# A change to a kernel

A Trainium2 kernel in Tile. Each change is traced through the code before it is run; then its result is given, and at the end why.

## The inputs

From the reference program:

~~~python
kernel_name = 'mk_decoder_postln_d1_seqx_r4_9b2fac'
~~~

The reference program's inputs, by name, type and shape:

~~~text
x: float32 [4, 512, 512]
ctx_1024: float32 [4, 512, 256]
L0_attn_Wc: float32 [512, 256]
L0_attn_bc: float32 [256]
L0_attn_Wq: float32 [256, 256]
L0_attn_bq: float32 [256]
L0_attn_Wk: float32 [256, 256]
L0_attn_bk: float32 [256]
L0_attn_Wv: float32 [256, 256]
L0_attn_bv: float32 [256]
L0_attn_rel_bias: float32 [257]
L0_attn_Wd: float32 [256, 512]
L0_attn_bd: float32 [512]
L0_xattn_in_proj_w: float32 [512, 256]
L0_xattn_conv_w: float32 [512, 4]
L0_xattn_conv_b: float32 [512]
L0_xattn_x_proj_w: float32 [48, 512]
L0_xattn_dt_proj_w: float32 [512, 16]
L0_xattn_dt_proj_b: float32 [512]
L0_xattn_A_log: float32 [512, 16]
L0_xattn_D: float32 [512]
L0_ffn_W_g: float32 [2048, 512]
L0_ffn_W_u: float32 [2048, 512]
L0_ffn_W_d: float32 [512, 2048]
~~~

## The kernel

This version passes the check below. Lines that stand in the diff are not repeated here, as marked.

~~~python
from contextlib import ExitStack
import concourse.bass as bass
import concourse.tile as tile
from concourse import mybir
from concourse.bass import ts
# ... lines 6 to 12 stand in the diff
P = 128
B = 4
# ... lines 15 to 21 stand in the diff
DM = 256
DI = 512
NE = DI // P
# ... lines 25 to 33 stand in the diff
@with_exitstack
def decoder_layer_kernel(
# ... lines 36 to 41 stand in the diff
    relb: bass.AP,
    wc: bass.AP,
    wq: bass.AP,
    wk: bass.AP,
    wv: bass.AP,
    wd: bass.AP,
    inT: bass.AP,
    xpT: bass.AP,
    dtT: bass.AP,
    wgT: bass.AP,
    wuT: bass.AP,
    wdT: bass.AP,
    out: bass.AP,
# ... lines 55 to 70 stand in the diff
    make_identity(nc, ident)
    identb = keep.tile([P, P], BF16, tag="identb", name="identb")
    nc.vector.tensor_copy(identb, ident)
    ones = keep.tile([P, P], F32, tag="ones", name="ones")
    nc.gpsimd.memset(ones, 1.0)
# ... lines 76 to 87 stand in the diff
        nc.scalar.activation(rs, rs, AF.Sqrt)
        nc.vector.reciprocal(rs, rs)
# ... lines 90 to 162 stand in the diff
                row[:, :HC].rearrange("p (h d) -> p h d", d=DH),
# ... lines 164 to 187 stand in the diff
            nc.vector.tensor_reduce(top, sc, AX.X, ALU.max)
            nc.gpsimd.tensor_tensor(sc, sc, top.unsqueeze(2).to_broadcast([P, HEADS, P]), ALU.subtract)
# ... lines 190 to 201 stand in the diff
            den = small.tile([P, HEADS, 1], F32, tag="den", name=f"den_{n}")
# ... lines 203 to 420 stand in the diff
    from concourse.bass_utils import run_bass_kernel_spmd
    a = {k: np.asarray(v) for k, v in inputs.items()}
    def at(name):
        return a["L0_attn_" + name]
    def xa(name):
        return a["L0_xattn_" + name]
    def columns(v, n):
        return v.reshape(-1, P, n).transpose(1, 0, 2).reshape(P, -1)
    vectors = [
        (at("bc"), 1),
        (at("bq"), 1),
        (at("bk"), 1),
        (xa("conv_w"), DC),
        (xa("conv_b"), 1),
        (xa("dt_proj_b"), 1),
        (xa("D"), 1),
        (xa("A_log"), DS),
    ]
# ... lines 439 to 444 stand in the diff
        "relb": at("rel_bias")[pos[None, :] - pos[:, None] + P],
        "wc": at("Wc"),
        "wq": at("Wq"),
        "wk": at("Wk"),
        "wv": at("Wv"),
        "wd": at("Wd"),
        "inT": xa("in_proj_w").T,
        "xpT": xa("x_proj_w").T,
        "dtT": xa("dt_proj_w").T,
        "wgT": a["L0_ffn_W_g"].T,
        "wuT": a["L0_ffn_W_u"].T,
        "wdT": a["L0_ffn_W_d"].T,
    }
    arrays = {f"in_{k}_dram": np.ascontiguousarray(v) for k, v in arrays.items()}
    nc = bacc.Bacc("TRN2", target_bir_lowering=False, num_devices=1)
    args = [
        nc.dram_tensor(k, v.shape, mybir.dt.from_np(v.dtype), kind="ExternalInput").ap() for k, v in arrays.items()
    ]
    args.append(nc.dram_tensor("out_0_dram", (B * S, H), F32, kind="ExternalOutput").ap())
    with tile.TileContext(nc) as tc:
        decoder_layer_kernel(tc, *args)
    r = run_bass_kernel_spmd(nc, [arrays], core_ids=[0])
    return r.results[0]["out_0_dram"].reshape(B, S, H)
~~~

## The check

Each version is built for the chip and then run in the instruction-level simulator with its race detector on. The run must end, and the outputs must be finite and agree with the reference within bounds. A version can fail by a data race, a semaphore race, a deadlock, NaN or inf, wrong values, a read of memory that it has not written, or a refusal by the build. The simulator fills memory that was never written with NaN and refuses most reads of bytes that still belong to an earlier tile. Tile gives a tile its slot at its first write; tiles of one tag take their slots in the order in which the code first writes them, while other ready work may be reordered; a deadlock over slots is found when the kernel is built.

## Change 1, to the kernel above

~~~diff
--- before.py
+++ after.py
@@ -6,7 +6,9 @@
 from concourse.masks import make_identity
 from concourse._compat import with_exitstack
 F32 = mybir.dt.float32
+F32R = mybir.dt.float32r
 BF16 = mybir.dt.bfloat16
+F8 = mybir.dt.float8e4
 AF = mybir.ActivationFunctionType
 ALU = mybir.AluOpType
 AX = mybir.AxisListType
@@ -15,7 +17,9 @@
 S = 512
 H = 512
 NT = S // P
+NC = H // P
 HC = 256
+NM = HC // P
 HEADS = 16
 DH = 16
 HPC = P // DH
@@ -25,9 +29,10 @@
 DS = 16
 DC = 4
 DR = 16
-NG = 2
+XD = DR + 2 * DS
 FF = 2048
 NF = FF // P
+HS = S // 2
 ROUND = 1.5 * 2.0**23
 C_BC, C_BQ, C_BK, C_CW, C_CB, C_DTB, C_D, C_AL = 0, 2, 4, 6, 22, 26, 30, 34
 N_COLS = 98
@@ -36,6 +41,7 @@
     ctx: ExitStack,
     tc: tile.TileContext,
     x: bass.AP,
+    xT: bass.AP,
     hidT: bass.AP,
     cols: bass.AP,
     rows: bass.AP,
@@ -55,16 +61,11 @@
 ):
     nc = tc.nc
     keep = ctx.enter_context(tc.tile_pool(name="keep", bufs=1, side="left"))
-    small = ctx.enter_context(tc.tile_pool(name="small", bufs=3, side="left"))
+    small = ctx.enter_context(tc.tile_pool(name="small", bufs=4, side="left"))
     psum = ctx.enter_context(tc.tile_pool(name="psum", bufs=4, space=bass.MemoryType.PSUM))
     dram = ctx.enter_context(tc.tile_pool(name="dram", bufs=2, space=bass.MemoryType.DRAM))
-    def bank(tag, name, dtype=F32):
-        return psum.tile([P, 512], dtype, tag=tag, name=name)
-    xs = [[keep.tile([P, H], F32, tag=f"x{b}_{t}", name=f"x{b}_{t}") for t in range(NT)] for b in range(B)]
-    def load_x(b):
-        for t in range(NT):
-            nc.sync.dma_start(out=xs[b][t], in_=x[ts(b * NT + t, P), :])
-    load_x(0)
+    def bank(name, dtype=F32):
+        return psum.tile([P, 512], dtype, tag="mm", name=name)
     col = keep.tile([P, N_COLS], F32, tag="col", name="col")
     nc.scalar.dma_start(out=col, in_=cols)
     ident = keep.tile([P, P], F32, tag="ident", name="ident")
@@ -76,12 +77,16 @@
     a_neg = keep.tile([P, NE * DS], F32, tag="a_neg", name="a_neg")
     nc.scalar.activation(a_neg, col[:, C_AL : C_AL + NE * DS], AF.Exp)
     nc.vector.tensor_scalar_mul(a_neg, a_neg, -1.0)
-    def moments(tiles, eps, what):
-        n = len(tiles)
+    bq_s = keep.tile([P, NM], F32, tag="bq_s", name="bq_s")
+    nc.vector.tensor_scalar_mul(bq_s, col[:, C_BQ : C_BQ + NM], DH**-0.5)
+    def col_at(c0, e):
+        return col[:, c0 + e : c0 + e + 1]
+    def moments(v, eps, what):
+        n = v.shape[1]
         mv = small.tile([P, n, 2], F32, tag="mv", name=f"mv_{what}")
-        for i, v in enumerate(tiles):
+        for i in range(n):
             st = small.tile([P, 6], F32, tag="st", name=f"st_{what}_{i}")
-            nc.vector.bn_stats(st, v)
+            nc.vector.bn_stats(st, v[:, i, :])
             nc.vector.bn_aggr(mv[:, i, :], st)
         rs = small.tile([P, n], F32, tag="rs", name=f"rs_{what}")
         nc.vector.tensor_scalar_add(rs, mv[:, :, 1], eps)
@@ -90,73 +95,190 @@
         return mv, rs
     def normalize(dst, src, mv, rs, i):
         nc.vector.tensor_scalar(dst, src, mv[:, i, 0:1], rs[:, i : i + 1], ALU.subtract, ALU.mult)
-    ssm_stack = ExitStack()
-    mw = ssm_stack.enter_context(tc.tile_pool(name="mw", bufs=1, side="right"))
-    mp = ssm_stack.enter_context(tc.tile_pool(name="mp", bufs=2, side="right"))
+    mw = ctx.enter_context(tc.tile_pool(name="mw", bufs=1, side="right"))
+    mp = ctx.enter_context(tc.tile_pool(name="mp", bufs=2, side="right"))
+    in_s = mw.tile([P, DM // P, DI], F32, tag="in_s", name="in_s")
+    nc.sync.dma_start(out=in_s, in_=inT.rearrange("(c p) n -> p c n", p=P))
+    xp_s = mw.tile([P, NE, XD], F32, tag="xp_s", name="xp_s")
+    nc.sync.dma_start(out=xp_s, in_=xpT.rearrange("(c p) n -> p c n", p=P))
+    dt_s = mw.tile([DR, DI], F32, tag="dt_s", name="dt_s")
+    nc.sync.dma_start(out=dt_s, in_=dtT)
+    x1d = [dram.tile([P, NT, H], F32, tag=f"x1d{b}", name=f"x1d{b}", bufs=1) for b in range(B)]
+    x2d = [dram.tile([P, NT, H], F32, tag=f"x2d{b}", name=f"x2d{b}", bufs=1) for b in range(B)]
+    ssm_state = {}
+    def ssm_inputs(b):
+        hT = mp.tile([P, DM // P, S], F32, tag="ex", name=f"hT{b}", bufs=1)
+        nc.sync.dma_start(out=hT, in_=hidT[b].rearrange("(c p) n -> p c n", p=P))
+        u = mp.tile([P, NE, S], F32, tag="u", name=f"u{b}", bufs=1)
+        xz = mp.tile([P, NE, DC - 1 + S], F32, tag="ln", name=f"xz{b}", bufs=1)
+        nc.gpsimd.memset(xz[:, :, : DC - 1], 0.0)
+        for e in range(NE):
+            pi = bank(f"in_ps{b}_{e}")
+            for c in range(DM // P):
+                nc.tensor.matmul(
+                    pi, lhsT=in_s[:, c, ts(e, P)], rhs=hT[:, c, :], start=(c == 0), stop=(c == DM // P - 1)
+                )
+            nc.scalar.copy(xz[:, e, DC - 1 :], pi)
+            w0 = C_CW + e * DC
+            nc.scalar.activation(
+                u[:, e, :], pi, AF.Identity, scale=col[:, w0 + DC - 1 : w0 + DC], bias=col_at(C_CB, e)
+            )
+            for k in range(DC - 1):
+                nc.vector.scalar_tensor_tensor(
+                    u[:, e, :], xz[:, e, k : k + S], col[:, w0 + k : w0 + k + 1], u[:, e, :], ALU.mult, ALU.add
+                )
+            yield
+        nc.scalar.activation(u, u, AF.Silu)
+        px = bank(f"xd_ps{b}")
+        for e in range(NE):
+            nc.tensor.matmul(px[:XD, :], lhsT=xp_s[:, e, :], rhs=u[:, e, :], start=(e == 0), stop=(e == NE - 1))
+        xd = mp.tile([XD, S], F32, tag="xd", name=f"xd{b}", bufs=1)
+        nc.scalar.copy(xd, px[:XD, :])
+        bd_ = dram.tile([DS, S], F32, tag="bcd", name=f"bcd{b}")
+        nc.sync.dma_start(out=bd_, in_=xd[DR : DR + DS, :])
+        pt = bank(f"xdT_ps{b}")
+        for t in range(NT):
+            nc.tensor.transpose(pt[:, t * XD : (t + 1) * XD], xd[:, ts(t, P)], ident[:XD, :XD])
+        xdT = mp.tile([P, NT, XD], F32, tag="xdT", name=f"xdT{b}")
+        nc.scalar.copy(xdT.rearrange("p t k -> p (t k)"), pt[:, : NT * XD])
+        yield
+        ex = mp.tile([P, NE, S], F32, tag="ex", name=f"ex{b}", bufs=1)
+        ln = mp.tile([P, NE, S], F32, tag="ln", name=f"ln{b}", bufs=1)
+        delta = mp.tile([P, NE, S], F32, tag="delta", name=f"delta{b}")
+        for e in range(NE):
+            pd = bank(f"dt_ps{b}_{e}")
+            nc.tensor.matmul(pd, lhsT=dt_s[:, ts(e, P)], rhs=xd[:DR, :], start=True, stop=True)
+            nc.scalar.activation(ex[:, e, :], pd, AF.Abs, bias=col_at(C_DTB, e))
+            nc.vector.tensor_scalar(delta[:, e, :], pd, col_at(C_DTB, e), 0.0, ALU.add, ALU.max)
+        nc.scalar.activation(ex, ex, AF.Exp, scale=-1.0)
+        nc.scalar.activation(ln, ex, AF.Ln, bias=1.0)
+        yield
+        du = mp.tile([P, NE, S], F32, tag="du", name=f"du{b}")
+        for e in range(NE):
+            nc.gpsimd.tensor_tensor(delta[:, e, :], delta[:, e, :], ln[:, e, :], ALU.add)
+            nc.gpsimd.tensor_scalar(ln[:, e, :], ex[:, e, :], 1.0, -1.0, ALU.add, ALU.add)
+            nc.gpsimd.tensor_tensor(ln[:, e, :], ex[:, e, :], ln[:, e, :], ALU.subtract)
+            nc.gpsimd.tensor_tensor(delta[:, e, :], delta[:, e, :], ln[:, e, :], ALU.add)
+            nc.gpsimd.tensor_tensor(du[:, e, :], delta[:, e, :], u[:, e, :], ALU.mult)
+            nc.scalar.activation(u[:, e, :], u[:, e, :], AF.Copy, scale=col_at(C_D, e))
+            yield
+        acc = mp.tile([P, NT, DI], F32, tag="acc", name=f"acc{b}")
+        for t in range(NT):
+            pt = bank(f"DuT_ps{b}_{t}")
+            for e in range(NE):
+                nc.tensor.transpose(pt[:, ts(e, P)], u[:, e, ts(t, P)], ident)
+            nc.scalar.copy(acc[:, t, :], pt)
+        ssm_state[b] = (delta, du, acc, xdT, bd_)
+        yield
+    def ssm_steps(b):
+        delta, du, acc, xdT, bd_ = ssm_state[b]
+        for n in range(DS):
+            bb = mp.tile([P, S], F32, tag="bb", name=f"bb{b}_{n}", bufs=3)
+            nc.sync.dma_start(out=bb, in_=bd_[n : n + 1, :].to_broadcast([P, S]))
+            sts = []
+            for g in range(NE // 2):
+                st = mp.tile([P, 2, S], F32, tag="state", name=f"state{b}_{n}_{g}", bufs=4)
+                nc.gpsimd.tensor_tensor(
+                    st, du[:, 2 * g : 2 * g + 2, :], bb.unsqueeze(1).to_broadcast([P, 2, S]), ALU.mult
+                )
+                for j in range(2):
+                    e = 2 * g + j
+                    da = psum.tile([P, S], F32, tag="da", name=f"da{b}_{n}_{e}", bufs=2)
+                    a = e * DS + n
+                    nc.scalar.activation(da, delta[:, e, :], AF.Exp, scale=a_neg[:, a : a + 1])
+                    nc.vector.tensor_tensor_scan(st[:, j, :], da, st[:, j, :], 0.0, ALU.mult, ALU.add)
+                    sts.append(st[:, j, :])
+            for t in range(NT):
+                pt = psum.tile([P, DI], F32, tag="sT", name=f"sT{b}_{n}_{t}", bufs=2)
+                for e in range(NE):
+                    nc.tensor.transpose(pt[:, ts(e, P)], sts[e][:, ts(t, P)], ident)
+                nc.vector.scalar_tensor_tensor(
+                    acc[:, t, :],
+                    pt,
+                    xdT[:, t, DR + DS + n : DR + DS + n + 1],
+                    acc[:, t, :],
+                    ALU.mult,
+                    ALU.add,
+                )
+            yield
+    def ssm_gate(b):
+        acc = ssm_state[b][2]
+        xs = mp.tile([P, NT, H], F32, tag="xg", name=f"xg{b}", bufs=1)
+        nc.sync.dma_start(out=xs, in_=x1d[b])
+        z = mp.tile([P, NE, S], F32, tag="ln", name=f"z{b}", bufs=1)
+        nc.scalar.activation(z, xs, AF.Silu)
+        for t in range(NT):
+            pt = bank(f"zT_ps{b}_{t}")
+            for e in range(NE):
+                nc.tensor.transpose(pt[:, ts(e, P)], z[:, e, ts(t, P)], ident)
+            nc.vector.tensor_tensor(acc[:, t, :], acc[:, t, :], pt, ALU.mult)
+            nc.gpsimd.tensor_tensor(xs[:, t, :], xs[:, t, :], acc[:, t, :], ALU.add)
+        mv, rs2 = moments(xs, 1e-5, f"m{b}")
+        for t in range(NT):
+            normalize(xs[:, t, :], xs[:, t, :], mv, rs2, t)
+        nc.sync.dma_start(out=x2d[b], in_=xs)
+        yield
     attn_stack = ExitStack()
-    aw = attn_stack.enter_context(tc.tile_pool(name="aw", bufs=1, side="left"))
-    ap = attn_stack.enter_context(tc.tile_pool(name="ap", bufs=2, side="left"))
-    wc_s = aw.tile([P, H // P, HC], F32, tag="wc", name="wc_s")
-    nc.scalar.dma_start(out=wc_s, in_=wc.rearrange("(c p) n -> p c n", p=P))
-    wqkv = []
-    for name, w in (("q", wq), ("k", wk), ("v", wv)):
-        w_s = aw.tile([P, HC // P, HC], F32, tag=f"w{name}", name=f"w{name}_s")
-        nc.scalar.dma_start(out=w_s, in_=w.rearrange("(c p) n -> p c n", p=P))
-        wqkv.append(w_s)
-    wq_s, wk_s, wv_s = wqkv
-    wd_s = aw.tile([P, HC // P, H], F32, tag="wd", name="wd_s")
-    nc.scalar.dma_start(out=wd_s, in_=wd.rearrange("(c p) n -> p c n", p=P))
-    row = aw.tile([P, HC + H], F32, tag="row", name="row")
-    nc.scalar.dma_start(out=row, in_=rows.to_broadcast([P, HC + H]))
-    bias = aw.tile([P, P], F32, tag="bias", name="bias")
-    nc.scalar.dma_start(out=bias, in_=relb)
-    own = aw.tile([P, HPC], F32, tag="own", name="own")
-    nc.gpsimd.memset(own, 1.0)
-    nc.gpsimd.affine_select(
-        out=own, in_=own, pattern=[[-DH, HPC]], compare_op=ALU.is_ge, fill=0.0, base=0, channel_multiplier=1
-    )
-    nc.gpsimd.affine_select(
-        out=own, in_=own, pattern=[[DH, HPC]], compare_op=ALU.is_ge, fill=0.0, base=DH - 1, channel_multiplier=-1
-    )
-    def attention(b):
-        xT = aw.tile([P, H // P, S], F32, tag="xT", name=f"xT{b}")
-        for c in range(H // P):
-            pt = bank("mm", f"xT_ps{b}_{c}")
-            for t in range(NT):
-                nc.tensor.transpose(pt[:, ts(t, P)], xs[b][t][:, ts(c, P)], ident)
-            nc.scalar.copy(xT[:, c, :], pt)
-        for t in range(NT):
-            nc.gpsimd.tensor_tensor(xs[b][t], xs[b][t], row[:, HC:], ALU.add)
-        cT = aw.tile([P, HC // P, S], F32, tag="cT", name=f"cT{b}")
-        for m in range(HC // P):
-            pc = bank("mm", f"c_ps{b}_{m}")
-            for c in range(H // P):
-                nc.tensor.matmul(
-                    pc, lhsT=wc_s[:, c, ts(m, P)], rhs=xT[:, c, :], start=(c == 0), stop=(c == H // P - 1)
-                )
-            nc.vector.tensor_scalar_add(cT[:, m, :], pc, col[:, C_BC + m : C_BC + m + 1])
-        qT = aw.tile([P, HC // P, S], F32, tag="qT", name=f"qT{b}")
-        kT = aw.tile([P, HC // P, S], F32, tag="kT", name=f"kT{b}")
-        for dst, w_s, c0, scale in ((qT, wq_s, C_BQ, DH**-0.5), (kT, wk_s, C_BK, 1.0)):
-            for m in range(HC // P):
-                pq = bank("mm", f"qk_ps{b}_{c0}_{m}")
-                for c in range(HC // P):
+    def attn_setup():
+        aw = attn_stack.enter_context(tc.tile_pool(name="aw", bufs=1, side="left"))
+        ap = attn_stack.enter_context(tc.tile_pool(name="ap", bufs=2, side="left"))
+        ws = {}
+        ws["c"] = aw.tile([P, NC, HC], F32, tag="wc", name="wc_s")
+        nc.scalar.dma_start(out=ws["c"], in_=wc.rearrange("(c p) n -> p c n", p=P))
+        for name, w in (("q", wq), ("k", wk), ("v", wv)):
+            ws[name] = aw.tile([P, NM, HC], F32, tag=f"w{name}", name=f"w{name}_s")
+            nc.scalar.dma_start(out=ws[name], in_=w.rearrange("(c p) n -> p c n", p=P))
+        ws["d"] = aw.tile([P, NM, H], F32, tag="wd", name="wd_s")
+        nc.scalar.dma_start(out=ws["d"], in_=wd.rearrange("(c p) n -> p c n", p=P))
+        ws["row"] = aw.tile([P, HC + H], F32, tag="row", name="row")
+        nc.scalar.dma_start(out=ws["row"], in_=rows.to_broadcast([P, HC + H]))
+        ws["bias"] = aw.tile([P, P], F32, tag="bias", name="bias")
+        nc.scalar.dma_start(out=ws["bias"], in_=relb)
+        own = aw.tile([P, HPC], F32, tag="own", name="own")
+        nc.gpsimd.memset(own, 1.0)
+        nc.gpsimd.affine_select(
+            out=own, in_=own, pattern=[[-DH, HPC]], compare_op=ALU.is_ge, fill=0.0, base=0, channel_multiplier=1
+        )
+        nc.gpsimd.affine_select(
+            out=own, in_=own, pattern=[[DH, HPC]], compare_op=ALU.is_ge, fill=0.0, base=DH - 1, channel_multiplier=-1
+        )
+        ws["own"] = own
+        return aw, ap, ws
+    def attention(b, aw, ap, ws):
+        xt = aw.tile([P, NC, S], F32, tag="xT", name=f"xT{b}")
+        nc.sync.dma_start(out=xt, in_=xT[b].rearrange("(c p) n -> p c n", p=P))
+        xs = aw.tile([P, NT, H], F32, tag="xa", name=f"xa{b}")
+        nc.sync.dma_start(out=xs, in_=x[b * S : (b + 1) * S, :].rearrange("(t p) n -> p t n", p=P))
+        row = ws["row"]
+        cT = aw.tile([P, NM, S], F32, tag="cT", name=f"cT{b}")
+        for m in range(NM):
+            pc = bank(f"c_ps{b}_{m}")
+            for c in range(NC):
+                nc.tensor.matmul(pc, lhsT=ws["c"][:, c, ts(m, P)], rhs=xt[:, c, :], start=(c == 0), stop=(c == NC - 1))
+            nc.scalar.activation(cT[:, m, :], pc, AF.Identity, bias=col_at(C_BC, m))
+        yield
+        qT = aw.tile([P, NM, S], F32, tag="qT", name=f"qT{b}")
+        kT = aw.tile([P, NM, S], F32, tag="kT", name=f"kT{b}")
+        for dst, w_s, bcol, scale in (
+            (qT, ws["q"], bq_s, DH**-0.5),
+            (kT, ws["k"], col[:, C_BK : C_BK + NM], 1.0),
+        ):
+            for m in range(NM):
+                pq = bank(f"{dst.name}_ps_{m}")
+                for c in range(NM):
                     nc.tensor.matmul(
-                        pq, lhsT=w_s[:, c, ts(m, P)], rhs=cT[:, c, :], start=(c == 0), stop=(c == HC // P - 1)
+                        pq, lhsT=w_s[:, c, ts(m, P)], rhs=cT[:, c, :], start=(c == 0), stop=(c == NM - 1)
                     )
-                nc.vector.tensor_scalar(
-                    dst[:, m, :], pq, col[:, c0 + m : c0 + m + 1], scale, ALU.add, ALU.mult
-                )
+                nc.scalar.activation(dst[:, m, :], pq, AF.Identity, bias=bcol[:, m : m + 1], scale=scale)
+        yield
         for w in range(NT):
             n = f"{b}_{w}"
             tok = ts(w, P)
             v1 = ap.tile([P, HEADS, DH + 1], F32, tag="v1", name=f"v1_{n}")
             nc.gpsimd.memset(v1[:, :, DH : DH + 1], 1.0)
-            pv = bank("mm", f"v_ps{n}")
-            for c in range(HC // P):
-                nc.tensor.matmul(
-                    pv[:, :HC], lhsT=cT[:, c, tok], rhs=wv_s[:, c, :], start=(c == 0), stop=(c == HC // P - 1)
-                )
+            pv = bank(f"v_ps{n}")
+            for c in range(NM):
+                nc.tensor.matmul(pv[:, :HC], lhsT=cT[:, c, tok], rhs=ws["v"][:, c, :], start=(c == 0), stop=(c == NM - 1))
             nc.vector.tensor_tensor(
                 v1[:, :, :DH],
                 pv[:, :HC].rearrange("p (h d) -> p h d", d=DH),
@@ -164,24 +286,22 @@
                 ALU.add,
             )
             sc = ap.tile([P, HEADS, P], F32, tag="sc", name=f"sc_{n}", bufs=1)
-            for c in range(HC // P):
+            for c in range(NM):
                 kh = ap.tile([P, HPC, P], F32, tag="kh", name=f"kh_{n}_{c}")
                 nc.gpsimd.tensor_tensor(
                     kh,
                     kT[:, c : c + 1, tok].to_broadcast([P, HPC, P]),
-                    own.unsqueeze(2).to_broadcast([P, HPC, P]),
+                    ws["own"].unsqueeze(2).to_broadcast([P, HPC, P]),
                     ALU.mult,
                 )
                 for g in range(2):
-                    psc = bank("mm", f"sc_ps{n}_{c}_{g}")
-                    nc.tensor.matmul(
-                        psc, lhsT=qT[:, c, tok], rhs=kh[:, 4 * g : 4 * g + 4, :], start=True, stop=True
-                    )
+                    psc = bank(f"sc_ps{n}_{c}_{g}")
+                    nc.tensor.matmul(psc, lhsT=qT[:, c, tok], rhs=kh[:, 4 * g : 4 * g + 4, :], start=True, stop=True)
                     h0 = c * HPC + 4 * g
                     nc.vector.tensor_tensor(
                         sc[:, h0 : h0 + 4, :],
                         psc.rearrange("p (h k) -> p h k", k=P),
-                        bias.unsqueeze(1).to_broadcast([P, 4, P]),
+                        ws["bias"].unsqueeze(1).to_broadcast([P, 4, P]),
                         ALU.add,
                     )
             top = small.tile([P, HEADS], F32, tag="top", name=f"top_{n}")
@@ -190,12 +310,12 @@
             nc.scalar.activation(sc, sc, AF.Exp)
             scT = ap.tile([P, HEADS, P], F32, tag="scT", name=f"scT_{n}", bufs=1)
             for g in range(HEADS // 4):
-                pt = bank("mm", f"scT_ps{n}_{g}")
+                pt = bank(f"scT_ps{n}_{g}")
                 for j in range(4):
                     nc.tensor.transpose(pt[:, ts(j, P)], sc[:, 4 * g + j, :], ident)
                 dst = scT[:, 4 * g : 4 * g + 4, :].rearrange("p h k -> p (h k)")
                 nc.scalar.copy(dst, pt)
-            pa = bank("mm", f"a_ps{n}")
+            pa = bank(f"a_ps{n}")
             pa3 = pa[:, : HEADS * (DH + 1)].rearrange("p (h d) -> p h d", d=DH + 1)
             for h in range(HEADS):
                 nc.tensor.matmul(pa3[:, h, :], lhsT=scT[:, h, :], rhs=v1[:, h, :], start=True, stop=True)
@@ -203,218 +323,169 @@
             nc.vector.reciprocal(den, pa3[:, :, DH : DH + 1])
             at = ap.tile([P, HC], F32, tag="at", name=f"at_{n}")
             nc.vector.tensor_tensor(
-                at.rearrange("p (h d) -> p h d", d=DH),
-                pa3[:, :, :DH],
-                den.to_broadcast([P, HEADS, DH]),
-                ALU.mult,
+                at.rearrange("p (h d) -> p h d", d=DH), pa3[:, :, :DH], den.to_broadcast([P, HEADS, DH]), ALU.mult
             )
-            pt = bank("mm", f"aT_ps{n}")
-            for c in range(HC // P):
+            pt = bank(f"aT_ps{n}")
+            for c in range(NM):
                 nc.tensor.transpose(pt[:, ts(c, P)], at[:, ts(c, P)], ident)
             aT = ap.tile([P, HC], F32, tag="aT", name=f"aT_{n}")
             nc.scalar.copy(aT, pt[:, :HC])
-            po = bank("mm", f"o_ps{n}")
-            for c in range(HC // P):
-                nc.tensor.matmul(
-                    po, lhsT=aT[:, ts(c, P)], rhs=wd_s[:, c, :], start=(c == 0), stop=(c == HC // P - 1)
-                )
-            nc.vector.tensor_tensor(xs[b][w], xs[b][w], po, ALU.add)
-        mv, rs = moments(xs[b], 1e-5, f"a{b}")
+            po = bank(f"o_ps{n}")
+            for c in range(NM):
+                nc.tensor.matmul(po, lhsT=aT[:, ts(c, P)], rhs=ws["d"][:, c, :], start=(c == 0), stop=(c == NM - 1))
+            nc.gpsimd.tensor_tensor(xs[:, w, :], xs[:, w, :], row[:, HC:], ALU.add)
+            nc.vector.tensor_tensor(xs[:, w, :], xs[:, w, :], po, ALU.add)
+            yield
+        mv, rs = moments(xs, 1e-5, f"a{b}")
         for t in range(NT):
-            normalize(xs[b][t], xs[b][t], mv, rs, t)
-    def ssm_weights():
-        in_s = mw.tile([P, DM // P, DI], F32, tag="in_s", name="in_s")
-        nc.sync.dma_start(out=in_s, in_=inT.rearrange("(c p) n -> p c n", p=P))
-        xp_s = mw.tile([P, NE, DR + 2 * DS], F32, tag="xp_s", name="xp_s")
-        nc.sync.dma_start(out=xp_s, in_=xpT.rearrange("(c p) n -> p c n", p=P))
-        dt_s = mw.tile([DR, DI], F32, tag="dt_s", name="dt_s")
-        nc.sync.dma_start(out=dt_s, in_=dtT)
-        return in_s, xp_s, dt_s
-    def col_at(c0, e):
-        return col[:, c0 + e : c0 + e + 1]
-    def temp(name):
-        return mp.tile([P, S], F32, tag="temp", name=name, bufs=5)
-    def ssm_inputs(b, in_s, xp_s, dt_s):
-        hT = mw.tile([P, DM // P, S], F32, tag="hT", name=f"hT{b}")
-        nc.sync.dma_start(out=hT, in_=hidT[b].rearrange("(c p) n -> p c n", p=P))
-        us, deltas, dus = [], [], []
-        for e in range(NE):
-            pi = bank("mm", f"in_ps{b}_{e}")
-            for c in range(DM // P):
-                nc.tensor.matmul(
-                    pi, lhsT=in_s[:, c, ts(e, P)], rhs=hT[:, c, :], start=(c == 0), stop=(c == DM // P - 1)
-                )
-            xz = mp.tile([P, DC - 1 + S], F32, tag="xz", name=f"xz{b}_{e}")
-            nc.gpsimd.memset(xz[:, : DC - 1], 0.0)
-            nc.scalar.copy(xz[:, DC - 1 :], pi)
-            u = mp.tile([P, S], F32, tag="u", name=f"u{b}_{e}", bufs=6)
-            w0 = C_CW + e * DC
-            nc.scalar.activation(u, pi, AF.Identity, scale=col[:, w0 + DC - 1 : w0 + DC])
-            for k in range(DC - 1):
-                nc.vector.scalar_tensor_tensor(
-                    u, xz[:, k : k + S], col[:, w0 + k : w0 + k + 1], u, ALU.mult, ALU.add
-                )
-            us.append(u)
-        for e in range(NE):
-            nc.scalar.activation(us[e], us[e], AF.Silu, bias=col_at(C_CB, e))
-        px = bank("mm", f"xd_ps{b}")
-        for e in range(NE):
-            nc.tensor.matmul(px[: DR + 2 * DS, :], lhsT=xp_s[:, e, :], rhs=us[e], start=(e == 0), stop=(e == NE - 1))
-        xd = mp.tile([DR + 2 * DS, S], F32, tag="xd", name=f"xd{b}")
-        nc.vector.tensor_copy(xd, px[: DR + 2 * DS, :])
-        bcd = dram.tile([2 * DS, S], F32, tag="bcd", name=f"bcd{b}")
-        nc.sync.dma_start(out=bcd, in_=xd[DR:, :])
-        es, rs = [], []
-        for e in range(NE):
-            pd = bank("mm", f"dt_ps{b}_{e}")
-            nc.tensor.matmul(pd, lhsT=dt_s[:, ts(e, P)], rhs=xd[:DR, :], start=True, stop=True)
-            t = temp(f"t{b}_{e}")
-            nc.scalar.activation(t, pd, AF.Abs, bias=col_at(C_DTB, e))
-            r = mp.tile([P, S], F32, tag="delta", name=f"delta{b}_{e}", bufs=6)
-            nc.vector.tensor_scalar(r, pd, col_at(C_DTB, e), 0.0, ALU.add, ALU.max)
-            es.append(t)
-            rs.append(r)
-        for e in range(NE):
-            nc.scalar.activation(es[e], es[e], AF.Exp, scale=-1.0)
-        for e in range(NE):
-            ln = temp(f"ln{b}_{e}")
-            nc.scalar.activation(ln, es[e], AF.Ln, bias=1.0)
-            nc.gpsimd.tensor_tensor(rs[e], rs[e], ln, ALU.add)
-            nc.gpsimd.tensor_scalar(ln, es[e], 1.0, -1.0, ALU.add, ALU.add)
-            nc.gpsimd.tensor_tensor(ln, es[e], ln, ALU.subtract)
-            nc.gpsimd.tensor_tensor(rs[e], rs[e], ln, ALU.add)
-            du = mp.tile([P, S], F32, tag="du", name=f"du{b}_{e}", bufs=6)
-            nc.gpsimd.tensor_tensor(du, rs[e], us[e], ALU.mult)
-            deltas.append(rs[e])
-            dus.append(du)
-        return us, deltas, dus, bcd
-    def ssm(b, us, deltas, dus, bcd):
-        ys = [bank("y", f"y_ps{b}_{e}") for e in range(NE)]
-        for g in range(DS // NG):
-            bb = mp.tile([P, NG, S], F32, tag="bb", name=f"bb{b}_{g}")
-            cc = mp.tile([P, NG, S], F32, tag="cc", name=f"cc{b}_{g}")
-            for dst, r0 in ((bb, g * NG), (cc, DS + g * NG)):
-                src = bcd[r0 : r0 + NG, :].rearrange("(o n) l -> o (n l)", o=1)
-                nc.sync.dma_start(
-                    out=dst.rearrange("p n l -> p (n l)"), in_=src.to_broadcast([P, NG * S])
-                )
-            for e in range(NE):
-                n = f"{b}_{g}_{e}"
-                da = mp.tile([P, NG, S], F32, tag="da", name=f"da{n}", bufs=3)
-                for j in range(NG):
-                    a = e * DS + g * NG + j
-                    nc.scalar.activation(da[:, j, :], deltas[e], AF.Exp, scale=a_neg[:, a : a + 1])
-                st = mp.tile([P, NG, S], F32, tag="state", name=f"state{n}", bufs=3)
-                nc.vector.tensor_tensor(st, dus[e].unsqueeze(1).to_broadcast([P, NG, S]), bb, ALU.mult)
-                for j in range(NG):
-                    nc.vector.tensor_tensor_scan(st[:, j, :], da[:, j, :], st[:, j, :], 0.0, ALU.mult, ALU.add)
-                nc.vector.tensor_tensor(st, st, cc, ALU.mult)
-                for j in range(NG):
-                    nc.tensor.matmul(
-                        ys[e],
-                        lhsT=ident,
-                        rhs=st[:, j, :],
-                        start=(g == 0 and j == 0),
-                        stop=(g == DS // NG - 1 and j == NG - 1),
-                    )
-        for e in range(NE):
-            z = temp(f"z{b}_{e}")
-            nc.scalar.activation(z, xs[b][e], AF.Silu)
-            nc.vector.scalar_tensor_tensor(us[e], us[e], col_at(C_D, e), ys[e], ALU.mult, ALU.add)
-            nc.gpsimd.tensor_tensor(us[e], us[e], z, ALU.mult)
-        for t in range(NT):
-            pt = bank("y", f"yT_ps{b}_{t}")
-            for e in range(NE):
-                nc.tensor.transpose(pt[:, ts(e, P)], us[e][:, ts(t, P)], ident)
-            nc.vector.tensor_tensor(xs[b][t], xs[b][t], pt, ALU.add)
-        mv, rs2 = moments(xs[b], 1e-5, f"m{b}")
-        for t in range(NT):
-            normalize(xs[b][t], xs[b][t], mv, rs2, t)
-    def ffn(b, fp, sg, su, sd):
-        qT = fp.tile([P, H // P, S], BF16, tag="qT", name=f"fqT{b}")
-        mv, rs = moments(xs[b], 1e-8, f"f{b}")
-        amax = small.tile([P, NT], F32, tag="amax", name=f"amax{b}")
+            normalize(xs[:, t, :], xs[:, t, :], mv, rs, t)
+        nc.sync.dma_start(out=x1d[b], in_=xs)
+        yield
+    def ffn_setup():
+        fw = ctx.enter_context(tc.tile_pool(name="fw", bufs=1, side="left"))
+        fp = ctx.enter_context(tc.tile_pool(name="fp", bufs=2, side="left"))
+        sg = fw.tile([P, NC, FF], F8, tag="sg", name="sg")
+        su = fw.tile([P, NC, FF], F8, tag="su", name="su")
+        for dst, w in ((sg, wgT), (su, wuT)):
+            for c in range(NC):
+                for k in range(0, FF, 512):
+                    raw = fp.tile([P, 512], F32, tag="xn", name=f"raw_{dst.name}_{c}_{k}")
+                    nc.sync.dma_start(out=raw, in_=w[ts(c, P), k : k + 512])
+                    nc.scalar.activation(dst[:, c, k : k + 512], raw, AF.Sign, saturate=False)
+            yield None
+        sd = fw.tile([P, NF, H], F32R, tag="sd", name="sd")
+        for f in range(NF):
+            raw = fp.tile([P, H], F32, tag="xn", name=f"raw_d_{f}")
+            nc.sync.dma_start(out=raw, in_=wdT[ts(f, P), :])
+            nc.scalar.activation(sd[:, f, :], raw, AF.Sign)
+            if f % 4 == 3:
+                yield None
+        yield fw, fp, sg, su, sd
+    def ffn(b, hf, fw, fp, sg, su, sd):
+        nt = HS // P
+        n = f"{b}_{hf}"
+        x2 = fp.tile([P, nt, H], F32, tag="x2", name=f"x2_{n}")
+        nc.sync.dma_start(out=x2, in_=x2d[b][:, hf * nt : (hf + 1) * nt, :])
+        qT = fp.tile([P, NC, HS], BF16, tag="fqT", name=f"fqT{n}")
+        mv, rs = moments(x2, 1e-8, f"f{n}")
+        amax = small.tile([P, nt], F32, tag="amax", name=f"amax{n}")
         qs = []
-        for t in range(NT):
-            v = fp.tile([P, H], F32, tag="xn", name=f"xn{b}_{t}")
-            normalize(v, xs[b][t], mv, rs, t)
+        for t in range(nt):
+            v = fp.tile([P, H], F32, tag="xn", name=f"xn{n}_{t}")
+            normalize(v, x2[:, t, :], mv, rs, t)
             nc.vector.tensor_reduce(amax[:, t : t + 1], v, AX.X, ALU.max, apply_absolute_value=True)
-            s = small.tile([P, 1], F32, tag="s", name=f"s{b}_{t}")
+            s = small.tile([P, 1], F32, tag="s", name=f"s{n}_{t}")
             nc.vector.reciprocal(s, amax[:, t : t + 1])
             nc.vector.tensor_scalar_mul(s, s, 127.0)
             nc.vector.tensor_scalar(v, v, s, ROUND, ALU.mult, ALU.add)
-            q = fp.tile([P, H], BF16, tag="q", name=f"q{b}_{t}", bufs=6)
+            q = fp.tile([P, H], BF16, tag="q", name=f"q{n}_{t}")
             nc.vector.tensor_scalar(q, v, -ROUND, -128.0, ALU.add, ALU.max)
             nc.vector.reciprocal(amax[:, t : t + 1], s)
             qs.append(q)
         inv_s = amax
-        for c in range(H // P):
-            pt = bank("y", f"fqT_ps{b}_{c}", BF16)
-            for t in range(NT):
-                nc.tensor.transpose(pt[:, ts(t, P)], qs[t][:, ts(c, P)], identb)
-            nc.vector.tensor_scalar_min(qT[:, c, :], pt, 127.0)
-        pb = bank("y", f"is_ps{b}")
-        for t in range(NT):
-            dg = fp.tile([P, P], F32, tag="dg", name=f"dg{b}_{t}")
+        for c2 in range(NC // 2):
+            pt = bank(f"fqT_ps{n}_{c2}", BF16)
+            for j in range(2):
+                for t in range(nt):
+                    nc.tensor.transpose(pt[:, j * HS + t * P : j * HS + (t + 1) * P], qs[t][:, ts(2 * c2 + j, P)], identb)
+            nc.vector.tensor_scalar_min(qT[:, 2 * c2 : 2 * c2 + 2, :].rearrange("p c t -> p (c t)"), pt, 127.0)
+        pb = bank(f"is_ps{n}")
+        for t in range(nt):
+            dg = fp.tile([P, P], F32, tag="dg", name=f"dg{n}_{t}", bufs=1)
             nc.gpsimd.tensor_scalar_mul(dg, ident, inv_s[:, t : t + 1])
             nc.tensor.matmul(pb[:, ts(t, P)], lhsT=ones, rhs=dg, start=True, stop=True)
-        isb = fp.tile([P, S], F32, tag="isb", name=f"isb{b}")
-        nc.scalar.copy(isb, pb)
-        ps = []
-        for f in range(NF):
-            pg = bank("mm", f"g_ps{b}_{f}")
-            for c in range(H // P):
-                nc.tensor.matmul(
-                    pg, lhsT=sg[:, c, ts(f, P)], rhs=qT[:, c, :], start=(c == 0), stop=(c == H // P - 1)
-                )
-            pu = bank("mm", f"u_ps{b}_{f}")
-            for c in range(H // P):
-                nc.tensor.matmul(
-                    pu, lhsT=su[:, c, ts(f, P)], rhs=qT[:, c, :], start=(c == 0), stop=(c == H // P - 1)
-                )
-            g = fp.tile([P, S], F32, tag="g", name=f"g{b}_{f}", bufs=3)
-            nc.vector.tensor_tensor(g, pg, isb, ALU.mult)
-            nc.scalar.activation(g, g, AF.Silu)
-            p = fp.tile([P, S], F32, tag="p", name=f"p{b}_{f}", bufs=24)
-            nc.vector.tensor_tensor(p, g, pu, ALU.mult)
-            ps.append(p)
-        for t in range(NT):
-            po = bank("y", f"d_ps{b}_{t}")
-            for f in range(NF):
-                nc.tensor.matmul(po, lhsT=ps[f][:, ts(t, P)], rhs=sd[:, f, :], start=(f == 0), stop=(f == NF - 1))
-            nc.vector.scalar_tensor_tensor(xs[b][t], po, inv_s[:, t : t + 1], xs[b][t], ALU.mult, ALU.add)
-        mv, rs = moments(xs[b], 1e-5, f"o{b}")
-        for t in range(NT):
-            o = fp.tile([P, H], F32, tag="o", name=f"o{b}_{t}")
-            normalize(o, xs[b][t], mv, rs, t)
-            nc.sync.dma_start(out=out[ts(b * NT + t, P), :], in_=o)
-    mws = ssm_weights()
-    for b in range(1, B):
-        load_x(b)
-    for b in range(B):
-        inputs = ssm_inputs(b, *mws)
-        attention(b)
-        if b == B - 1:
-            attn_stack.close()
-            fw = ctx.enter_context(tc.tile_pool(name="fw", bufs=1, side="left"))
-            sg = fw.tile([P, H // P, FF], BF16, tag="sg", name="sg")
-            su = fw.tile([P, H // P, FF], BF16, tag="su", name="su")
-            for dst, w in ((sg, wgT), (su, wuT)):
-                for c in range(H // P):
-                    raw = fw.tile([P, FF], F32, tag="raw", name=f"raw_{dst.name}_{c}", bufs=2)
-                    nc.sync.dma_start(out=raw, in_=w[ts(c, P), :])
-                    nc.scalar.activation(dst[:, c, :], raw, AF.Sign)
-        ssm(b, *inputs)
-    ssm_stack.close()
-    fp = ctx.enter_context(tc.tile_pool(name="fp", bufs=2, side="right"))
-    sd = fp.tile([P, NF, H], F32, tag="sd", name="sd", bufs=1)
-    for f in range(0, NF, 4):
-        nc.sync.dma_start(
-            out=sd[:, f : f + 4, :], in_=wdT[f * P : (f + 4) * P, :].rearrange("(c p) n -> p c n", p=P)
-        )
-        nc.scalar.activation(sd[:, f : f + 4, :], sd[:, f : f + 4, :], AF.Sign)
-    for b in range(B):
-        ffn(b, fp, sg, su, sd)
+        isb = fp.tile([P, HS], F32, tag="isb", name=f"isb{n}", bufs=1)
+        nc.scalar.copy(isb, pb[:, :HS])
+        yield
+        gs = fw.tile([P, NF, HS], F32, tag="gs", name=f"gs{n}")
+        for f2 in range(NF // 2):
+            pg = bank(f"g_ps{n}_{f2}")
+            for j in range(2):
+                for c in range(NC):
+                    nc.tensor.matmul(
+                        pg[:, ts(j, HS)],
+                        lhsT=sg[:, c, ts(2 * f2 + j, P)],
+                        rhs=qT[:, c, :],
+                        start=(c == 0),
+                        stop=(c == NC - 1),
+                    )
+            nc.vector.tensor_tensor(
+                gs[:, 2 * f2 : 2 * f2 + 2, :],
+                pg.rearrange("p (j t) -> p j t", t=HS),
+                isb.unsqueeze(1).to_broadcast([P, 2, HS]),
+                ALU.mult,
+            )
+            if f2 % 4 == 3:
+                yield
+        nc.scalar.activation(gs, gs, AF.Silu)
+        pos = [bank(f"d_ps{n}_{t}") for t in range(nt)]
+        for f2 in range(NF // 2):
+            pu = bank(f"u_ps{n}_{f2}")
+            for j in range(2):
+                for c in range(NC):
+                    nc.tensor.matmul(
+                        pu[:, ts(j, HS)],
+                        lhsT=su[:, c, ts(2 * f2 + j, P)],
+                        rhs=qT[:, c, :],
+                        start=(c == 0),
+                        stop=(c == NC - 1),
+                    )
+            g2 = gs[:, 2 * f2 : 2 * f2 + 2, :]
+            nc.vector.tensor_tensor(g2, g2, pu.rearrange("p (j t) -> p j t", t=HS), ALU.mult)
+            hi = fp.tile([P, 2, HS], F32R, tag="hi", name=f"hi{n}_{f2}")
+            nc.scalar.copy(hi, g2)
+            lo = fp.tile([P, 2, HS], F32R, tag="lo", name=f"lo{n}_{f2}")
+            nc.gpsimd.tensor_tensor(lo, g2, hi.bitcast(F32), ALU.subtract)
+            for j in range(2):
+                f = 2 * f2 + j
+                for part in (hi, lo):
+                    for t in range(nt):
+                        nc.tensor.matmul(
+                            pos[t],
+                            lhsT=part[:, j, ts(t, P)],
+                            rhs=sd[:, f, :],
+                            start=(f == 0 and part is hi),
+                            stop=(f == NF - 1 and part is lo),
+                        )
+            if f2 % 4 == 3:
+                yield
+        for t in range(nt):
+            nc.vector.scalar_tensor_tensor(
+                x2[:, t, :], pos[t], inv_s[:, t : t + 1], x2[:, t, :], ALU.mult, ALU.add
+            )
+        mv, rs = moments(x2, 1e-5, f"o{n}")
+        for t in range(nt):
+            normalize(x2[:, t, :], x2[:, t, :], mv, rs, t)
+        r0 = b * S + hf * HS
+        nc.sync.dma_start(out=out[r0 : r0 + HS, :].rearrange("(t p) n -> p t n", p=P), in_=x2)
+        yield
+    def run(g):
+        for _ in g:
+            pass
+    def chain(*gs):
+        for g in gs:
+            yield from g
+    def weave(main, side, total):
+        done, i = 0, 0
+        for _ in main:
+            i += 1
+            while done * DS < i * total and next(side, run) is not run:
+                done += 1
+        for _ in side:
+            pass
+    aps = attn_setup()
+    run(ssm_inputs(0))
+    weave(ssm_steps(0), chain(attention(0, *aps), ssm_inputs(1), attention(1, *aps)), 26)
+    weave(ssm_steps(1), chain(ssm_gate(0), attention(2, *aps), ssm_inputs(2), attention(3, *aps)), 26)
+    attn_stack.close()
+    res = None
+    for res in ffn_setup():
+        pass
+    ffns = lambda *bs: chain(*[ffn(b, hf, *res) for b in bs for hf in range(2)])
+    weave(ssm_steps(2), chain(ssm_gate(1), ssm_inputs(3), ffns(0)), 26)
+    weave(ssm_steps(3), chain(ssm_gate(2), ffns(1, 2)), 26)
+    run(ssm_gate(3))
+    run(ffns(3))
 def kernel(**inputs):
     import numpy as np
     import concourse.bacc as bacc
@@ -439,6 +510,7 @@
     pos = np.arange(P)
     arrays = {
         "x": a["x"].reshape(B * S, H),
+        "xT": a["x"].transpose(0, 2, 1),
         "hidT": a["ctx_1024"].transpose(0, 2, 1),
         "cols": np.concatenate([columns(v, n) for v, n in vectors], axis=1),
         "rows": np.concatenate([at("bv"), at("bd")])[None, :],
~~~

### Trace

1. Hunks in order.
- Adds F32R, F8, NC=4, NM=2, XD=48, HS=256; drops NG; new input `xT`.
- `small` bufs 3→4; `bank` always uses tag "mm" (tag "y" gone); resident `xs` removed.
- `bq_s` added; `moments` takes one 3-D tile.
- SSM rewritten as generators: SBUF tags ex, u, ln, xd, xdT, delta, du, acc, bb, state, xg; PSUM tags "da" and "sT" (bufs=2); DRAM x1d, x2d, bcd.
- Attention as a generator; `xt`, `xs` loaded by DMA, result stored to `x1d[b]`.
- FFN: fp8 `sg`/`su`, F32R `sd`, `hi`, `lo`; half sequences; `weave` interleaves.
- Host passes "xT".

2. PSUM banks: mm 4 + da 2 + sT 2 = 8 of 8. In the FFN, `pos` holds two mm slots and `pu` rotates in the other two. The side chain is sequential and `ssm_steps` takes no mm tile, so no slot cycle forms on mm.

3. Right-side SBUF per partition, KiB. `mw`: in_s 4096 B, xp_s 768 B, dt_s 2048 B = 6.75. `mp`: ex 8, u 8, ln 4·515·4 = 8240 B (8.06), xd 2, xdT 2×768 B = 1.5, delta 16, du 16, acc 16, bb 6, state 4×4 = 16, xg 8 = 105.56. Both pools are now entered on `ctx`, so 112.3 stays to the end.

4. Left side, attention phase. `keep`: col 392 B, ident 512, identb 256, ones 512, a_neg 256, bq_s 8: about 2. `small` about 1. `aw`: wc 4, wq/wk/wv 6, wd 4, row 3, bias 0.5, xT 8, xa 8, cT/qT/kT 12 = 45.5. `ap`: v1 2.1, sc 8, kh 8, scT 8, at 2, aT 2 = 30.1. Total about 191, below 208.

5. Left side, FFN phase. `fw`: sg 8192, su 8192, sd 32768, gs 16384 = 65536 B. `fp`: xn 4096, x2 8192, fqT 4096, q 2048, dg 512, isb 1024, hi 4096, lo 4096 = 28160 B. Right side in bytes: 6912 + 8192 + 8192 + 8256 + 2048 + 1536 + 3·16384 + 6144 + 16384 + 8192 = 115008. keep about 1984. small at 4 slots of 32-byte multiples: mv 128, st 128, rs 128, top 256, den 256, amax 128, s 128 = 1152. Sum 65536 + 28160 + 115008 + 1984 + 1152 = 211840 B against about 208 KiB. It fits by about 1.1 KiB; the Trainium skill, "SBUF — State Buffer", gives the 208 only approximately, so the margin is thin.

6. Does tag "ex" (bufs=1) cycle? hT{b} is read by the in_ps matmuls only; ex{b} is written after them and read by the delta loop. hT{b+1} follows. Order closes.

7. Tag "ln" (bufs=1), in code order: xz0, ln0, xz1, ln1, z0, xz2, ln2, z1, xz3, ln3, z2, z3. z0 is written after `ssm_steps(0)` is finished in code, and its readers need acc0 final, which depends on nothing later. xz2 waits for z0's transposes, which come earlier. No back edge.

8. Two-slot tags. acc2 is written in the second weave after `ssm_gate(0)`, the last user of acc0; delta2, du2, xdT2, bcd2 follow the end of steps(0). acc3 follows `ssm_gate(1)`. `u` (bufs=1) is last read by the DuT transposes inside `ssm_inputs`. `weave` drains the side with `for _ in side`, so `ssm_state[1]` exists before steps(1) starts. `aw` tag "xa": xa1 waits for `x1d[0]` store, issued earlier.

9. FFN slots. "xn": v0, v1 in two slots, each released after `q`. "q" needs 2 live, has 2. "mv"/"rs": two per half, four slots; `amax` lives to the final scalar_tensor_tensor, four slots. `gs{n+1}` waits on the last `lo` of half n. All releases precede in code.

10. SSM values. The conv bias moves into the Identity activation: scale·pi + bias, then three taps, then Silu: same sum. `bd_` takes xd rows 16..31 (B); `xdT[:, t, 32+n]` is C, n=15 gives column 47 < 48. `du` is formed before `u` is scaled by D; Tile orders that write after the GpSimd read. acc[t][token, e·128+p] starts as (D·u)ᵀ and gains stateᵀ·C[token, n]. The gate: `z[:, e, ts(t,P)]` transposed equals the old `xs[b][e]` used as channel-major z and transposed later. The scan's a = e·16+n, last 63, inside a_neg.

11. Operand legality there. `da` is written by ScalarE in F32 to PSUM and is the scan's only PSUM input; the Trainium skill, "PSUM — Partial Sum Buffer", allows one PSUM tensor input and 4-byte writes. GpSimd touches only SBUF in `st`, `xs`, `lo`, `dg`. The xd transposes: input [48,128], identity [48,48], output [128,48] at columns t·48, up to 192, all read columns written.

12. Attention values. `bq_s` = bq·0.25 with scale 0.25 gives (pq+bq)·0.25. `xT[b]` is the host transpose, so `xt[p,c,s]` = x[s, c·128+p]. The bd row is added per window before `po`. `x1d`, `x2d` are written by `dma_start(out=x1d[b]...)` and `out=x2d[b]` before their reads in code; ffn(b) follows ssm_gate(b).

13. PSUM groups. `pg` half j=1 starts after j=0 has stopped; the start clears bits only, data of j=0 remains. `pos[0]`, `pos[1]` are separate banks, started at f=0/hi, stopped at f=15/lo. The BF16 `pt` is filled at j·256+t·128, all 512 columns, even runs. `pb[:, :256]` is written by t=0,1.

14. New dtypes. Signs ±1 or 0 are exact in fp8 and any reduced format; q is an integer within ±128, exact in bf16. The gate matmul pairs an fp8 stationary with a bf16 moving operand; the Trainium skill does not say whether mixed types are accepted. `saturate=False` on the fp8 output cannot be checked from the printed lines. `sd`, `hi` (ScalarE) and `lo` (GpSimd) are each produced as F32R tiles, and both matmul operands are F32R. `hi.bitcast(F32)` is read after `nc.scalar.copy(hi, g2)`; hi+lo restores g2 to near fp32. Whether GpSimd may write F32R is likewise not stated.

15. Output rows: r0 = b·512 + hf·256, matching `x2d[b][:, 2hf:2hf+2]`; last half covers rows 1792..2047. inv_s scaling occurs before Silu via `isb` and once after the down matmul.

16. Weighing. No race, slot cycle, unwritten read or value error follows from the printed lines. Open risks are all build refusals: the thin SBUF margin, the fp8×bf16 matmul, `saturate=False` on the fp8 output, the F32R writes. The riskiest new access is the single "ln" slot reused by z{b}, closed by `ssm_gate` standing before the next `ssm_inputs` in each chain. The forecast is a pass, with refusal next.

Verdict before the run: it passes the check (chance of passing: 62 in 100).

### Result

The version passed the check.

## Why change 1 passed

A near version deadlocked:

~~~text
DeadlockException: Deadlock detected!
Tile v1_3_2_3125 (needed by I-3126, InstMemset from kernel.py::274) is waiting for a slot of tag 'v1' of pool 'ap' (bufs=2); all of that tag's slots are held by v1_3_0_2917, v1_3_1_3000.
Tile c_ps3_0_2845 (needed by I-2846, InstMatmult from kernel.py::253) is waiting for a slot of tag 'mm' of pool 'psum' (bufs=4); all of that tag's slots are held by DuT_ps2_0_2774, DuT_ps2_1_2780, DuT_ps2_2_2786, DuT_ps2_3_2792.
Tile acc2_2773 (needed by I-2779, InstTensorCopy from kernel.py::169) is waiting for a slot of tag 'acc' of pool 'mp' (bufs=2); all of that tag's slots are held by acc0_222, acc1_1198.
[cut]
~~~

From that version to this one (the hunks that bear on the fault; 5 others are left out):

~~~diff
--- before.py
+++ after.py
@@ -201,6 +202,7 @@
                 )
             yield
-    def ssm_gate(b, xs):
+    def ssm_gate(b):
         acc = ssm_state[b][2]
+        xs = mp.tile([P, NT, H], F32, tag="xg", name=f"xg{b}", bufs=1)
         nc.sync.dma_start(out=xs, in_=x1d[b])
         z = mp.tile([P, NE, S], F32, tag="ln", name=f"z{b}", bufs=1)
@@ -472,19 +477,14 @@
     run(ssm_inputs(0))
     weave(ssm_steps(0), chain(attention(0, *aps), ssm_inputs(1), attention(1, *aps)), 26)
-    weave(ssm_steps(1), chain(attention(2, *aps), ssm_inputs(2), attention(3, *aps)), 26)
+    weave(ssm_steps(1), chain(ssm_gate(0), attention(2, *aps), ssm_inputs(2), attention(3, *aps)), 26)
     attn_stack.close()
     res = None
     for res in ffn_setup():
         pass
-    fw, fp = res[:2]
-    def later(b):
-        xs = fw.tile([P, NT, H], F32, tag="xs", name=f"xs{b}")
-        ssm_gate(b, xs)
-        yield
-        for hf in range(2):
-            yield from ffn(b, hf, xs, *res)
-    weave(ssm_steps(2), chain(ssm_inputs(3), later(0)), 24)
-    weave(ssm_steps(3), chain(later(1), later(2)), 30)
-    run(later(3))
+    ffns = lambda *bs: chain(*[ffn(b, hf, *res) for b in bs for hf in range(2)])
+    weave(ssm_steps(2), chain(ssm_gate(1), ssm_inputs(3), ffns(0)), 26)
+    weave(ssm_steps(3), chain(ssm_gate(2), ffns(1, 2)), 26)
+    run(ssm_gate(3))
+    run(ffns(3))
 def kernel(**inputs):
     import numpy as np
~~~

The weakest place is tag "acc" in `mp` (bufs=2). `acc{b}` is written at the end of `ssm_inputs(b)` and last read in `ssm_gate(b)`. A third tile of a two-slot tag needs one of the first two released by work that does not itself wait on the third. This rule comes from the code and the message, not from a skill page.

The line that keeps it is `chain(ssm_gate(0), attention(2, *aps), ssm_inputs(2), attention(3, *aps))`. The gate of batch 0 stands before `ssm_inputs(2)`, and `chain(ssm_gate(1), ssm_inputs(3), ffns(0))` does the same for acc3. The move needs `xs` taken from another pool than `fw`, here `mp` (tag "xg"), since `fw` is not open yet.

The near version ran `ssm_gate(0)` only inside `later(0)`, one weave later. The message follows from that:
- acc2_2773 waits on acc0_222 and acc1_1198.
- The copy from `pt` into `acc` (I-2779, an InstTensorCopy in that version) therefore cannot empty DuT_ps2_0 to DuT_ps2_3, which hold all four "mm" slots.
- c_ps3_0_2845 gets no bank, and v1_3_2_3125 stalls behind it.

The closing link is likely the gate's own `zT_ps` banks, also tag "mm", without which acc0 is never released. The message is cut and does not name it. That deadlock yields no program. The pass settles nothing about fp8 or F32R results on the chip (not run).

The trace in hindsight. Step 8 decided it: acc2 follows `ssm_gate(0)`.

- Step 2, "sequential ... so no slot cycle forms on mm", is a false inference. The printed hunks show no difference in either premise, yet in the near version four DuT_ps2 tiles held "mm".
- Step 7, "its readers need acc0 final", is false. z0's readers are the transposes; acc0 is read by the multiply with `pt`.
- Step 16, "in each chain", is false. The first chain has no gate; gate b precedes `ssm_inputs(b+2)`. The printed part of the message names "acc", not "ln".

The sums recount: 115008 and 211840 B. Step 5 had the limit only approximately, and step 14 left legality open. The build accepted the space, fp8×bf16, `saturate=False` and the F32R writes.

To carry over. When stages of several batches are interleaved by generators, list for each tag with bufs=n where each tile is last read, and check that at a further tile's first write one of the n slots is free or is released by work that does not itself wait on that tile. Check also whether the PSUM tiles feeding that write can occupy every slot of a tag that the releasing stage needs.
